# A change to a kernel

A Trainium2 kernel in raw Bass for eight cores. Each change is traced through the code before it is run; then its result is given, and at the end why.

## The inputs

From the reference program:

~~~python
kernel_name = 'mk_adj_resnorm_d2_adj_256_ad6de9'
~~~

The reference program's inputs, by name, type and shape, before any split over the cores:

~~~text
x: float32 [16, 1024, 256]
adj: float32 [16, 1024, 1024]
L0_gnn_W1: float32 [5, 256, 512]
L0_gnn_b1: float32 [5, 512]
L0_gnn_W2: float32 [5, 512, 256]
L0_gnn_b2: float32 [5, 256]
L0_gnn_fusion_w: float32 [5]
L1_gnn_w_se: float32 [3, 256]
L1_gnn_b_se: float32 [3]
L1_gnn_conv1_w: float32 [256, 256, 1]
L1_gnn_bn1_g: float32 [256]
L1_gnn_bn1_b: float32 [256]
L1_gnn_bn1_m: float32 [256]
L1_gnn_bn1_v: float32 [256]
L1_gnn_conv2_w: float32 [256, 256, 17]
L1_gnn_bn2_g: float32 [256]
L1_gnn_bn2_b: float32 [256]
L1_gnn_bn2_m: float32 [256]
L1_gnn_bn2_v: float32 [256]
L1_gnn_w_msg: float32 [256, 256]
L1_gnn_b_msg: float32 [256]
L1_gnn_w_ih: float32 [768, 512]
L1_gnn_b_ih: float32 [768]
L1_gnn_w_hh: float32 [768, 256]
L1_gnn_b_hh: float32 [768]
~~~

## The kernel

This version passes the check below. Parts that the changes do not touch are left out, as marked.

~~~python
from contextlib import ExitStack
import numpy as np
import concourse.bass as bass
from concourse import mybir
P = 128
NCORES = 8
NB, N, D = 16, 1024, 256
B = NB // NCORES
DC = D // P
NT = N // P
H2 = N // 2
DH = 512
# ... lines 13 to 17 left out
GP = 32
GR = B * GP
TAPS, PAD = 17, 8
NPAIR = (TAPS + 1) // 2
PQ = (N + 2 * PAD) // 4
HQ = PQ + 2
EPS = 1e-5
# ... lines 25 to 37 left out
    def sem(self, name):
        return self.ctx.enter_context(self.nc.semaphore(f"{self.tag}_{name}"))
# ... lines 40 to 42 left out
    def sb(self, name, shape, dt=F32):
        at = self.end
        self.end += -(-4 * int(np.prod(shape[1:])) // 32) * 32
        assert self.end <= self.limit, (name, self.end - self.limit)
        return self.nc.alloc_sbuf_tensor_at(name, shape, dt, offset=at)
class Shared:
    pass
def products(nc, out, pairs, start=True, stop=True):
    last = None
    steps = [(a, b) for ah, al, bh, bl in pairs for a, b in ((ah, bh), (ah, bl), (al, bh))]
    for k, (a, b) in enumerate(steps):
        last = nc.tensor.matmul(out, a, b, start=start and k == 0, stop=stop and k == len(steps) - 1)
    return last
def whole_program(nc, t):
    with ExitStack() as ctx:
        m = Space(nc, ctx, "f")
        TAP_BYTES = 4 * DC * NPAIR * D
        STREAM_BYTES = 4 * 2 * DC * 2 * PQ
        SLOTS = 3
        at = [-(-nc.sbuf_base // 32) * 32]
# ... lines 63 to 67 left out
        xhi = f.xhi = x_place.sb("xhi", [P, B, DC, N], F32R)
        xlo = f.xlo = x_place.sb("xlo", [P, B, DC, N], F32R)
# ... lines 70 to 72 left out
        f.ylo = pair_place.sb("ylo", [P, DC, B, N], F32R)
        w2_place = Region(nc, pair_place.end - 4 * DC * B * N, TAP_BYTES)
        f.even, f.odd = region(TAP_BYTES), region(TAP_BYTES)
        even = Region(nc, f.even.end, TAP_BYTES).sb("even", [P, DC, NPAIR, D])
        odd = Region(nc, f.odd.end, TAP_BYTES).sb("odd", [P, DC, NPAIR, D])
        f.taps = region(4 * 4 * DC * 3 * D)
# ... lines 79 to 88 left out
        Dhi = Region(nc, f.stream_hi[0].end, SLOTS * STREAM_BYTES).sb("Dhi", [P, SLOTS, 2 * DC, 2, PQ], F32R)
        Dt = Region(nc, f.stream_lo[0].end, SLOTS * STREAM_BYTES).sb("Dt", [P, SLOTS, 2 * DC, 2, PQ])
        Dlo = Region(nc, f.stream_lo[0].end, SLOTS * STREAM_BYTES).sb("Dlo", [P, SLOTS, 2 * DC, 2, PQ], F32R)
# ... lines 92 to 106 left out
        A = g.sb("A", [GR, NG, GR])
# ... lines 108 to 110 left out
        wmax, wsum, wrec = [g.sb(n, [GR, 1]) for n in ("wmax", "wsum", "wrec")]
# ... lines 112 to 122 left out
        stats = g.sb("stats", [P, B, NT, 6])
        mv = g.sb("mv", [P, B, NT, 2])
        mark = g.sb("mark", [P, 1])
        veps, rstd, negmean, offset = [g.sb(n, [P, B, NT]) for n in ("veps", "rstd", "negmean", "offset")]
# ... lines 127 to 130 left out
        scale = f.spare.sb("scale", [P, 2, DC])
        shift = f.spare.sb("shift", [P, 2, DC])
        minus_scale = f.spare.sb("minus_scale", [P, DC])
        half = f.half = f.spare.sb("half", [P, B * NT])
# ... lines 135 to 146 left out
        wl = m.sem("taps_loaded")
        hset = m.sem("half_set")
        pads = m.sem("pads_zeroed")
# ... lines 150 to 156 left out
        gm = m.sem("group_multiplied")
# ... lines 158 to 177 left out
        gs = m.sem("pairs_summed")
        outer_r = m.sem("outer_taps_summed")
        mid_r = m.sem("inner_taps_ready")
        wh = m.sem("tap_hi_ready")
        wo = m.sem("tap_lo_ready")
        pr = m.sem("P_ready")
        dr0 = m.sem("D_first_half_ready")
        dr = m.sem("D_ready")
        dh = m.sem("D_hi_ready")
        dl = m.sem("D_lo_ready")
        c2 = m.sem("conv2_multiplied")
        mr0 = m.sem("M_first_ready")
# ... lines 190 to 196 stand in the diff
        ADDS = {0: (0,), 3: (1,), 1: (0, 1), 2: (0, 1)}
        START = {j: [(0, 0), (1, 1), (0, 3)] for j in (0, 1, 2)} | {3: [(1, 0), (0, 2), (1, 3)]}
        LAST_USE = [max(n for n, sm in enumerate(SUMS) if sm[2] == k) for k in range(ND)]
        OPS = [(n, odd, co) for n, sm in enumerate(SUMS) if n > 1 for odd in ADDS[sm[1]] for co in range(DC)]
        OPS_TO = [sum(o[0] <= n for o in OPS) for n in range(NS)]
        STREAM_AT = {LAST_USE[k - SLOTS] + 1: k for k in range(SLOTS, ND)}
        DW = PQ - 1
# ... lines 204 to 215 left out
        def taps(c, i):
            if c == 1:
                return pairs[:].rearrange("p c k n -> p (c k) n")[:, i::3, :]
            return (even, odd)[c // 2][:].rearrange("p c k n -> p (c k) n")[:, i::3, :]
# ... lines 220 to 222 left out
        FILLS = [(w[0], int(w[1])) for w in "U0 U1 T0 U2 U3 U4 H0 H1 S0 H2 S1 O0 H3 S2 O1 H4 S3 O2 S4 O3 O4".split()]
        ACT_FILLS = [w for w in FILLS if w[0] in "UHS"]
# ... lines 225 to 228 left out
        def h_bank(e, c):
            return pY[2 + c] if e % 2 else pH[c]
# ... lines 231 to 237 stand in the diff
            def _(sp):
                def load_x(e):
                    q, nh = e % 2, 1 - e // 2
                    sp.dma_start(x1[:, q, 4 * nh:4 * nh + 4, :], t["x"][q][:, 4 * nh:4 * nh + 4, :]).then_inc(x_ld[e], 16)
                sp.dma_start(x0T[:], t["l0_xT"]).then_inc(ld, 16)
# ... lines 243 to 258 left out
                nodes_early, nodes_late = nodes_sync(sp)
# ... lines 260 to 262 left out
            def _(pool):
# ... lines 264 to 269 left out
                def rstd_of(ph):
                    bs, ks = PHASES[ph]
                    at = (slice(None), slice(bs[0], bs[-1] + 1), slice(ks[0], ks[-1] + 1))
                    pool.wait_ge(vep, 2 * ph + 2)
                    h = half[:, 0:len(bs) * len(ks)].rearrange("p (b k) -> p b k", b=len(bs))
# ... lines 275 to 302 stand in the diff
                rstd_of(0)
                pool.wait_ge(chain, 1)
                nc.gpsimd.tensor_tensor(bnp[:].rearrange("p a c -> p (a c)"), scale[:].rearrange("p a c -> p (a c)"),
# ... lines 306 to 327 stand in the diff
                def taps_high(n):
                    src, inner = tap_source(n)
                    if n == 1:
                        act.wait_ge(gs, 1)
# ... lines 332 to 337 left out
                def scale_x(ph):
                    act.wait_ge(rst, 2 * ph + 2)
                    for b, k in PHASE_TILES[ph]:
                        nc.scalar.activation(x1[:, b, k, :], x1[:, b, k, :], ACT.Identity, scale=rstd[:, b, k:k + 1],
                                             bias=offset[:, b, k:k + 1]).then_inc(x1r, 1)
# ... lines 343 to 455 left out
            def _(v):
# ... lines 457 to 463 left out
                def norm(ph):
                    bs, ks = PHASES[ph]
                    at = (slice(None), slice(bs[0], bs[-1] + 1), slice(ks[0], ks[-1] + 1))
                    for b, k in PHASE_TILES[ph]:
                        nc.vector.bn_stats(stats[:, b, k, :], x1[:, b, k, :]).then_inc(bst, 1)
                    v.wait_ge(bst, TILES_TO[ph])
                    nc.vector.memset(mark[:, :], 0.0)
                    for b, k in PHASE_TILES[ph]:
                        nc.vector.bn_aggr(mv[:, b, k, :], stats[:, b, k, :]).then_inc(bag, 1)
                    v.wait_ge(bag, TILES_TO[ph])
                    nc.vector.tensor_scalar(veps[at], mv[at + (1,)], EPS, None, ALU.add).then_inc(vep, 1)
                    nc.vector.tensor_scalar(negmean[at], mv[at + (0,)], -1.0, None, ALU.mult).then_inc(vep, 1)
# ... lines 476 to 485 left out
                def low_x(e):
                    bs, cols = span(e)
# ... lines 488 to 491 left out
                def bias_out(k):
# ... lines 493 to 495 left out
                    nc.vector.tensor_tensor(pre[:, k % 2], bank_of("O", k)[0:GP, :].rearrange("p (b d) -> p b d", b=B),
                                            b2[:, k, :].unsqueeze(1).to_broadcast([GP, B, D]), ALU.add).then_inc(orr, 1)
                def add_out(k):
                    if k == 0:
                        return
                    v.wait_ge(ar, k + 1)
# ... lines 502 to 507 stand in the diff
                        v.wait_ge(mid_r, 2 * a + 1)
                    else:
                        v.wait_ge(outer_r, a + 1)
                        v.wait_ge(wo, 4 * a + 2)
                    nc.vector.tensor_tensor(taps(c, 1 if minus else 2), taps(c, 0), taps(c, 1),
                                            ALU.subtract if minus else ALU.add).then_inc(mid_r, 1)
# ... lines 514 to 521 left out
                def stream(k):
                    c, j, a = PS[k // 3], k % 3, k % SLOTS
                    to = Dt[:, a]
# ... lines 525 to 532 left out
                    S = h4[:, :, 1::2, :] if c == 1 else Pt[:, :, :, :]
                    lo, hi = slice(0, DW), slice(1, DW + 1)
                    if k >= SLOTS:
                        v.wait_ge(c2, DC * (LAST_USE[k - SLOTS] + 1))
                    if k == 0:
                        for i in range(DC):
                            v.wait_ge(hr, DC * (NU - 1) + i + 1)
# ... lines 540 to 550 stand in the diff
                        nc.vector.tensor_tensor(to[:, :, 0, lo], S[:, :, 1, lo], S[:, :, 0, hi], ALU.add)
                        nc.vector.tensor_tensor(to[:, :, 1, lo], S[:, :, 0, hi], S[:, :, 1, hi], ALU.add).then_inc(dr, 1)
                    else:
                        nc.vector.tensor_tensor(to[:, :, 0, lo], S[:, :, 0, hi], S[:, :, 1, lo], ALU.subtract)
                        nc.vector.tensor_tensor(to[:, :, 1, lo], S[:, :, 1, hi], S[:, :, 0, hi], ALU.subtract).then_inc(dr, 1)
                def y_part(co, p, odd):
                    return y[:, co, :, :].rearrange("p b (w r) -> p b w r", r=4)[:, :, :, 2 * odd + p]
                def sums(n, ops=slice(None)):
# ... lines 559 to 563 left out
                    to = Y0 if c == 0 else M0
                    for odd, co in [(odd, co) for odd in ADDS[j] for co in range(DC)][ops]:
                        at = OPS.index((n, odd, co))
# ... lines 567 to 581 left out
                def add_up(p, co):
                    v.wait_ge(yi, B * co + B)
                    v.wait_ge(sr, OPS_TO[7 if p == 0 else 3])
                    for odd in range(2):
                        view = y_part(co, p, odd)
                        ins = nc.vector.scalar_tensor_tensor(
# ... lines 588 to 606 stand in the diff
                link(nc.vector.tensor_reduce(deg[:, :], A[:], axis=AX, op=ALU.add))
                link(nc.vector.tensor_scalar(deg0[:, :], deg[:, :], 0.0, None, ALU.is_equal))
                link(nc.vector.tensor_tensor(dsafe[:, :], deg[:, :], deg0[:, :], ALU.add))
                link(nc.vector.tensor_scalar(dhave[:, :], deg0[:, :], -1.0, 1.0, ALU.mult, ALU.add))
                link(nc.vector.tensor_reduce(wrec[:, :], fw, axis=AX, op=ALU.max))
                nc.vector.tensor_scalar(wmax[:, :], wrec[:, :], -1.0, None, ALU.mult).then_inc(wm, 1)
# ... lines 613 to 649 left out
                nc.vector.tensor_tensor(taps(1, 0), taps(0, 0), taps(2, 0), ALU.add).then_inc(gs0, 1)
# ... lines 651 to 654 left out
                low_x(4)
# ... lines 656 to 666 stand in the diff
                    if n > 2:
# ... lines 668 to 670 left out
                    if n == NS - 2:
                        operands(0, 0)
                    if 1 <= n < NS - 1:
                        taps_low(n + 1)
                    if n == NS - 3:
# ... lines 676 to 681 stand in the diff
                        inner_taps(n // 4, 1)
                    if n == 2:
                        nodes_early()
                    if n == NS - 2:
                        operands(0, 1)
                    if n >= NS - 2:
# ... lines 688 to 700 left out
            def _(pe):
# ... lines 702 to 733 left out
                def bank_free(step, k):
                    fill = FILLS.index((step, k))
                    if fill >= 4:
                        await_read(*FILLS[fill - 4])
# ... lines 738 to 763 left out
                        ins = nc.tensor.matmul(bank_of("S", k)[0:GR, 0:D], hT[:, k, e, :], w2[k][:, e, :],
                                               start=e == 0, stop=e == HC - 1)
# ... lines 766 to 816 left out
                multiply_s, multiply_rows, dist, multiply_msg, nodes_late = nodes_tensor(pe)
# ... lines 818 to 829 left out
def nodes_stage(nc, t, m, f):
    SR = 12
    LR = 16
    XK = 2 * DC
    BT = NT // 2
    xhi, xlo, y, half = f.xhi, f.xlo, f.y, f.half
# ... lines 836 to 842 left out
    rows = f.spare.sb("rows", [LR, 6])
    stats = f.spare.sb("n_stats", [P, BT, 6])
    mv = f.spare.sb("n_mv", [P, BT, 2])
    mark = f.spare.sb("n_mark", [P, 1])
    veps = f.spare.sb("n_veps", [P, BT])
    rstd = f.spare.sb("n_rstd", [P, BT])
    offset = f.spare.sb("n_offset", [P, BT])
    gbias = f.spare.sb("gbias", [P, 2, 3 * DC])
    rz_bias = f.spare.sb("rz_bias", [P, 2 * DC])
# ... lines 852 to 854 left out
    msgh = f.even.sb("msgh", [P, NT, D], F32R)
    msgl = f.even.sb("msgl", [P, NT, D], F32R)
    mt_ = f.h.sb("mt", [P, 2, 2 * D])
    ss_place = Region(nc, f.h.end, 2 * 4 * H2)
    ss = f.h.sb("ss", [SK, 2, H2])
    outt = ss_place.sb("outt", [P, BT, D])
# ... lines 861 to 872 stand in the diff
    z1 = f.stream_hi[0].sb("z1", [P, H2])
    stage_c = Region(nc, f.stream_lo[1].end, 2 * 4 * W3)
    mhi = f.stream_lo[1].sb("mhi", [P, 2, DC, H2], F32R)
    stage_a = Region(nc, f.stream_hi[1].end, 2 * 4 * W3)
    chi = f.stream_hi[1].sb("chi", [P, 2, DC, H2], F32R)
# ... lines 878 to 880 left out
    mlo = f.stream_lo[2].sb("mlo", [P, 2, DC, H2], F32R)
    places = [r.sb(f"wstg{k}", [P, W3])[:, :] for k, r in enumerate((stage_a, stage_a, stage_c, stage_c, stage_b, stage_b))]
    wihh = f.taps.sb("wihh", [P, XK, 3 * D], F32R)
    wihl = f.taps.sb("wihl", [P, XK, 3 * D], F32R)
    whhh = f.sums.sb("whhh", [P, DC, 3 * D], F32R)
    whhl = f.sums.sb("whhl", [P, DC, 3 * D], F32R)
    xu = f.sums.sb("xu", [P, DC, H2])
    pN, pG, pP, pD = f.pY[0:2], f.pY[2:4], f.pT, f.pH
    zz = (z0, z1)
# ... lines 890 to 893 left out
    wo = m.sem("n_weights_lo")
    bs = m.sem("n_biases_summed")
    hs = m.sem("n_constants_set")
    ch_r = m.sem("n_xcT_hi_ready")
    cl_r = m.sem("n_xcT_lo_ready")
# ... lines 899 to 904 left out
    vt_r = m.sem("n_rows_partial")
    lr_r = m.sem("n_LR_ready")
# ... lines 907 to 914 left out
    ah_r = m.sem("n_A_hi_ready")
    alo_r = m.sem("n_A_lo_ready")
# ... lines 917 to 919 left out
    g_m = m.sem("n_gate_multiplied")
    hid_r = m.sem("n_hidden_halved")
    r_r = m.sem("n_r_tanh")
    z_r = m.sem("n_z_tanh")
    t_r = m.sem("n_r_hidden")
    na_r = m.sem("n_n_arg")
# ... lines 926 to 928 left out
    u_r = m.sem("n_x_minus_n")
    v_r = m.sem("n_z_share")
    res_r = m.sem("n_residual_ready")
    tp_m = m.sem("n_residual_transposed")
    g_s = m.sem("n_stats_ready")
    g_a = m.sem("n_mean_var_ready")
    g_v = m.sem("n_var_eps_ready")
# ... lines 936 to 941 stand in the diff
    WTS = ([(t["w_se"], wse[:], wseh[:], wsel[:])]
           + [(t["w_msg"][:, k, :], wmstg[:, k, :], wmh[:, k, :], wml[:, k, :]) for k in range(DC)]
           + [(src, place, hi, lo) for (src, hi, lo), place in zip(gate_weights, places)])
    NW, NM = len(WTS), 1 + DC
    wl = [m.sem(f"n_weights_staged{n}") for n in range(NW)]
    def first(n):
        return n == 0
    STEPS = 2 * NT
    FIRST_GATE = range(NM, NM + DC)
    GATE_AT = {1: NM + 2, 2: NM + 3, 4: NM + 4, 5: NM + 5}
    FILL = [("hid", 0), ("hid", 1), ("r", 0), ("r", 1), ("in", 0), ("in", 1), ("z", 0), ("z", 1)]
# ... lines 953 to 958 stand in the diff
    def half_of(g):
        b, h = divmod(g, 2)
        return b, h, slice(h * H2, (h + 1) * H2)
    def sync(sp):
# ... lines 963 to 970 left out
        def store(g, half):
            b, h, _sl = half_of(g)
            at = slice(half * 2, half * 2 + 2)
            sp.wait_ge(o_r, BT * g + 2 * half + 2)
            sp.dma_start(t["out"][b][:, BT * h + 2 * half:BT * h + 2 * half + 2, :], outt[:, at, :]).then_inc(o_st, 16)
# ... lines 976 to 995 left out
        def late():
# ... lines 997 to 1007 left out
            sp.wait_ge(f.multiplied, DC * f.NS)
            for n in range(NM + 2 * DC, NW):
# ... lines 1010 to 1048 stand in the diff
            _s, place, hi, _l = WTS[n]
            act.wait_ge(wl[n], 16)
            nc.scalar.copy(hi, place).then_inc(wh, 1)
# ... lines 1052 to 1078 left out
        def hi_A(b, n):
            act.wait_ge(a_r, STEPS * b + n + 1)
            if first(b) and n == 0:
                act.wait_ge(f.multiplied, DC * (f.NS - 2))
            if n >= 3:
                act.wait_ge(av, STEPS * b + n - 2)
            elif not first(b):
# ... lines 1086 to 1097 stand in the diff
                act.wait_ge(g_m, NF * (2 * (b - 1) + h + 1))
            for c in range(DC):
                nc.scalar.copy(mhi[:, h, c, :], pN[c][:, :]).then_inc(nh_r, 1)
        def halve_hidden(g, c):
            act.wait_ge(g_m, NF * g + c + 1)
# ... lines 1103 to 1107 left out
        def tanh_r(g, c):
# ... lines 1109 to 1111 left out
            nc.scalar.activation(rn[:, c, :], pG[c][:, :], ACT.Tanh, scale=0.5, bias=rz_bias[:, c:c + 1]).then_inc(r_r, 1)
        def tanh_n(g, c):
            act.wait_ge(na_r, 2 * g + c + 1)
            nc.scalar.activation(rn[:, c, :], rn[:, c, :], ACT.Tanh, bias=gbias[:, 0, 2 * DC + c:2 * DC + c + 1]).then_inc(n_r, 1)
        def tanh_z(g, c):
            act.wait_ge(g_m, NF * g + 6 + c + 1)
# ... lines 1118 to 1130 stand in the diff
            for n in range(STEPS):
                g = block_at(b, n)
                if n + 3 < STEPS:
                    exps(b, n + 3)
                if n + 2 < STEPS:
# ... lines 1136 to 1151 left out
                if n == STEPS - 1:
                    hi_n(b, 1)
                    if nxt:
                        exps(b + 1, 0)
                        exps(b + 1, 1)
# ... lines 1157 to 1164 stand in the diff
                hi_msg(b + 1, 1)
                hi_A(b + 1, 1)
                exps(b + 1, 2)
        def early():
            for n in range(NM):
                weights_high(n)
# ... lines 1171 to 1181 stand in the diff
            _s, place, hi, lo = WTS[n]
            v.wait_ge(wh, n + 1)
            nc.vector.tensor_tensor(lo, place, hi.bitcast(F32), ALU.subtract).then_inc(wo, 1)
        def operands(b, h):
# ... lines 1186 to 1199 stand in the diff
                v.wait_ge(s_r, 2 * b + h + 1)
                if not first(b):
                    v.wait_ge(v_m, 2 * b - 1 + h)
                nc.vector.tensor_tensor(ss[SQ:SQ + SR, h, :], ss[0:SR, h, :], ss[0:SR, h, :], ALU.mult).then_inc(s2_r, 1)
        def low_msg(b, k):
# ... lines 1205 to 1211 left out
            if k:
# ... lines 1213 to 1215 left out
                nc.vector.scalar_tensor_tensor(low, mt_[:, (k - 1) % 2, :], 0.0, high,
                                               ALU.max, ALU.subtract).then_inc(mg_l, 1)
        def mask(b, n):
# ... lines 1219 to 1224 stand in the diff
                nc.vector.tensor_tensor(mlo[:, h, c, :], pN[c][:, :], mhi[:, h, c, :].bitcast(F32), ALU.subtract).then_inc(nl_r, 1)
        def gate_biases():
            v.wait_ge(gb, 32)
            nc.vector.tensor_tensor(rz_bias[:, :], gbias[:, 0, 0:2 * DC], gbias[:, 1, 0:2 * DC], ALU.add).then_inc(bs, 1)
            nc.vector.tensor_scalar(hid_bias[:, :], gbias[:, 1, 2 * DC:3 * DC], 0.5, None, ALU.mult)
            v.wait_ge(bs, 1)
            nc.vector.tensor_scalar(rz_bias[:, :], rz_bias[:, :], 0.5, None, ALU.mult).then_inc(bs, 1)
        def sum_x(g):
            b, _h, sl = half_of(g)
# ... lines 1234 to 1245 left out
        def mix(g):
# ... lines 1247 to 1250 left out
            nc.vector.tensor_tensor(wsum[:, :, :], xu[:, :, :], rn[:, :, :], ALU.add).then_inc(w_r, 1)
            v.wait_ge(w_r, g + 1)
            nc.vector.tensor_tensor(xu[:, :, :], xu[:, :, :], rn[:, :, :], ALU.subtract).then_inc(u_r, 1)
        def update(g, c):
            v.wait_ge(z_r, 2 * g + c + 1)
            v.wait_ge(u_r, g + 1)
# ... lines 1257 to 1275 stand in the diff
                sum_x(g)
            if kind == "r":
                r_times_hidden(g, c)
            if kind == "in":
# ... lines 1280 to 1293 stand in the diff
                    last_sums(n)
                if first(b) and n == 7:
# ... lines 1296 to 1302 left out
                if n == NT - 1:
                    low_n(b, 0)
                if n == STEPS - 1:
                    low_n(b, 1)
                    if nxt:
# ... lines 1308 to 1314 stand in the diff
                    mean_offset(g - 1)
# ... lines 1316 to 1321 left out
                weights_low(n)
# ... lines 1323 to 1336 stand in the diff
            if first(b):
                pe.wait_ge(wo, NM)
                pe.wait_ge(ld, 48)
            for h in range(2):
                sl = slice(h * H2, (h + 1) * H2)
# ... lines 1342 to 1368 left out
        def gather(b, n):
# ... lines 1370 to 1376 left out
            for c in range(DC):
                cs = slice(c * P, (c + 1) * P)
                ins = products(nc, pN[c][:, :], [(msgh[:, k, cs], msgl[:, k, cs], Ahi[:, a], Alo[:, a])],
                               start=k == 0, stop=k == NT - 1)
            ins.then_inc(av, 1)
        def bank_free(g, kind, c):
            if kind == "hid" and g:
                pe.wait_ge(z_r, 2 * (g - 1) + c + 1)
            if kind == "r":
                pe.wait_ge(hid_r, 2 * g + c + 1)
            if kind == "in":
# ... lines 1388 to 1421 stand in the diff
        def body(b):
            nxt = b + 1 < B
            for n in range(STEPS):
                g = block_at(b, n)
# ... lines 1426 to 1432 stand in the diff
                    transpose_out(g - 1)
# ... lines 1434 to 1448 left out
                    multiply_msg(b + 1, pair)
# ... lines 1450 to 1460 stand in the diff
          "l0_w2", "l0_b2", "conv1_w", "conv2_w", "bn", "w_ih", "w_hh", "w_msg", "w_se", "b_se", "sel",
          "rows", "b_ih", "b_hh", "b_msg"]
def build(nc, t):
    whole_program(nc, t)
def constants():
# ... lines 1466 to 1468 left out
    for g, idx in enumerate(GROUPS):
        for q in range(B):
            rows = GP * q + np.array(idx)
# ... lines 1472 to 1477 left out
    rows = np.zeros((16, 6), np.float32)
# ... lines 1479 to 1481 left out
    rows[14, 0] = rows[15, 1] = 1
    rows[[0, 1, 2, 6, 7, 8], 3] = 2
    rows[[3, 4, 5, 9, 10, 11], 4] = 2
    rows[12, 3] = rows[13, 4] = 1
# ... lines 1486 to 1491 left out
    def rep(v, rows=P):
# ... lines 1493 to 1525 left out
    for core in range(NCORES):
# ... lines 1527 to 1537 left out
~~~

## The check

Each version is built for the chip and then run in the instruction-level simulator with its race detector on. The run must end, and the outputs must be finite and agree with the reference within bounds. A version can fail by a data race, a semaphore race, a deadlock, NaN or inf, wrong values, a read of memory that it has not written, or a refusal by the build. The simulator fills memory that was never written with NaN and refuses most reads of bytes that still belong to an earlier tile. The race detector takes semaphore waits and drains, with what follows from them, as order. Queue order serves between TensorE's matmuls and transposes, except in the row-tile case below; on another engine it does not order a compute instruction's write after an earlier compute instruction's read, whatever the distance. It also counts as data races, when nothing orders them, two engines on one PSUM bank and 32-partition quadrant, reads included; two matmuls from different row tiles of one tiling mode into one bank and quadrant; and two Pool instructions in which different Q7 cores both read or both write the same 16 partitions, the cores being counted from each operand's start partition. A wait on an engine's compute instruction covers its earlier compute instructions. Most reads of SBUF or PSUM bytes last written under another tensor's name are refused, padding included.

## Change 1, to the kernel above

~~~diff
--- before.py
+++ after.py
@@ -190,7 +190,6 @@
         sr = m.sem("sums_ready")
         yi = m.sem("y_set")
         ya = m.sem("y_added")
-        yr = m.sem("y_ready")
         PS = (1, 0, 2)
         SUMS = [(c, j, 3 * a + max(0, k - 1)) for a, c in enumerate(PS) for k, j in enumerate((0, 3, 1, 2))]
         NS, ND = len(SUMS), 9
@@ -231,7 +230,7 @@
         def all_groups(x):
             return x[:, :].unsqueeze(2).to_broadcast([GR, NG, GR])
         f.NS, f.ND, f.pY, f.pT, f.pH, f.ident = NS, ND, pY, pT, pH, ident
-        f.taps_split, f.multiplied, f.streams, f.y_added, f.y_ready = wo, c2, dr, ya, yr
+        f.taps_split, f.multiplied, f.streams, f.y_added, f.y_summed, f.Y_SUMS = wo, c2, dr, ya, sr, OPS_TO[NS - 1]
         nodes_sync, nodes_gpsimd, nodes_scalar, nodes_vector, nodes_tensor = nodes_stage(nc, t, m, f)
         with nc.Block() as block:
             @block.sync
@@ -275,28 +274,6 @@
                     nc.gpsimd.tensor_tensor(rstd[at], veps[at], h, ALU.pow).then_inc(rst, 1)
                     pool.wait_ge(rst, 2 * ph + 1)
                     nc.gpsimd.tensor_tensor(offset[at], negmean[at], rstd[at], ALU.mult).then_inc(rst, 1)
-                def outer_taps(a):
-                    c = PS[a]
-                    if a == 0:
-                        pool.wait_ge(gs, 1)
-                    pool.wait_ge(wo, 4 * a + 1)
-                    nc.gpsimd.tensor_tensor(taps(c, 0), taps(c, 0), taps(c, 2), ALU.add).then_inc(outer_r, 1)
-                def sum_pairs():
-                    pool.wait_ge(wl, 32 * DC)
-                    pool.wait_ge(pads, 1)
-                    pool.wait_ge(gm, len(ACT_FILLS))
-                    for i in (2, 1):
-                        nc.gpsimd.tensor_tensor(taps(1, i), taps(0, i), taps(2, i), ALU.add).then_inc(gs, 1)
-                def low_d(k):
-                    a = k % SLOTS
-                    for i in range(DC):
-                        pool.wait_ge(dh, DC * k + i + 1)
-                        ch = slice(2 * i, 2 * i + 2)
-                        nc.gpsimd.tensor_tensor(Dlo[:, a, ch, :, 0:DW], Dt[:, a, ch, :, 0:DW],
-                                                Dhi[:, a, ch, :, 0:DW].bitcast(F32), ALU.subtract).then_inc(dl, 1)
-                def set_y(co, b):
-                    nc.gpsimd.tensor_tensor(y[:, co, b, :], xhi[:, b, co, :].bitcast(F32), xlo[:, b, co, :].bitcast(F32),
-                                            ALU.add).then_inc(yi, 1)
                 nodes_early, nodes_late = nodes_gpsimd(pool)
                 pool.wait_ge(dve, 5)
                 nc.gpsimd.tensor_tensor(dpow[:, :], dsafe[:, :], ghalf[:, :], ALU.pow).then_inc(pw, 1)
@@ -306,22 +283,7 @@
                                         half[:, 0:2 * DC], ALU.pow).then_inc(pows, 1)
                 for ph in range(1, 4):
                     rstd_of(ph)
-                sum_pairs()
-                outer_taps(0)
-                for k in range(1, SLOTS):
-                    low_d(k)
-                for n in range(NS):
-                    if n in (3, 7):
-                        outer_taps((n + 1) // 4)
-                    if n in STREAM_AT:
-                        if STREAM_AT[n] == ND - 1:
-                            nodes_early()
-                        low_d(STREAM_AT[n])
-                    if n == 5:
-                        pool.wait_ge(wo, 4)
-                        for co in range(DC):
-                            for b in range(B):
-                                set_y(co, b)
+                nodes_early()
                 nodes_late()
             @block.scalar
             def _(act):
@@ -502,6 +464,24 @@
                     if k > 1:
                         v.wait_ge(fr_g, k - 1)
                     nc.vector.tensor_tensor(fused[:, :, :], fused[:, :, :], act2[:, k % 2], ALU.add).then_inc(fr_g, 1)
+                def sum_pairs(i):
+                    nc.vector.tensor_tensor(taps(1, i), taps(0, i), taps(2, i), ALU.add).then_inc(gs, 1)
+                def outer_taps(a):
+                    c = PS[a]
+                    if a == 0:
+                        v.wait_ge(gs, 1)
+                    v.wait_ge(wo, 4 * a + 1)
+                    nc.vector.tensor_tensor(taps(c, 0), taps(c, 0), taps(c, 2), ALU.add).then_inc(outer_r, 1)
+                def low_d(k):
+                    a = k % SLOTS
+                    for i in range(DC):
+                        v.wait_ge(dh, DC * k + i + 1)
+                        ch = slice(2 * i, 2 * i + 2)
+                        nc.vector.tensor_tensor(Dlo[:, a, ch, :, 0:DW], Dt[:, a, ch, :, 0:DW],
+                                                Dhi[:, a, ch, :, 0:DW].bitcast(F32), ALU.subtract).then_inc(dl, 1)
+                def set_y(co, b):
+                    nc.vector.scalar_tensor_tensor(y[:, co, b, :], xhi[:, b, co, :].bitcast(F32), shift[:, 1, co:co + 1],
+                                                   xlo[:, b, co, :].bitcast(F32), ALU.add, ALU.add).then_inc(yi, 1)
                 def inner_taps(a, minus):
                     c = PS[a]
                     if minus:
@@ -540,11 +520,7 @@
                             ch = slice(2 * i, 2 * i + 2)
                             nc.vector.tensor_tensor(to[:, ch, :, lo], S[:, ch, :, lo], S[:, ch, :, hi],
                                                     ALU.subtract).then_inc((dr0, dr)[i], 1)
-                        for i in range(DC):
-                            v.wait_ge(dh, i + 1)
-                            ch = slice(2 * i, 2 * i + 2)
-                            nc.vector.tensor_tensor(Dlo[:, 0, ch, :, lo], to[:, ch, :, lo], Dhi[:, 0, ch, :, lo].bitcast(F32),
-                                                    ALU.subtract).then_inc(dl, 1)
+                        low_d(0)
                     elif j == 0:
                         nc.vector.tensor_tensor(to[:, :, :, lo], S[:, :, :, lo], S[:, :, :, hi], ALU.subtract).then_inc(dr, 1)
                     elif j == 1:
@@ -588,19 +564,9 @@
                             view, (Y0, M0)[p][:, co, odd, :].rearrange("p (b w) -> p b w", b=B), scale[:, 1, co:co + 1], view,
                             ALU.mult, ALU.add)
                     ins.then_inc(ya, 1)
-                def relu_y(b, co):
-                    v.wait_ge(ya, 2 * DC)
-                    v.wait_ge(sr, OPS_TO[NS - 1])
-                    nc.vector.tensor_scalar(y[:, co, b, :], y[:, co, b, :], shift[:, 1, co:co + 1], 0.0,
-                                            ALU.add, ALU.max).then_inc(yr, 1)
                 def last_sums(n):
                     if n < 4:
                         sums(NS - 1, slice(n, n + 1))
-                    if n in (4, 5):
-                        relu_y(0, n - 4)
-                    if n == 9:
-                        for co in range(DC):
-                            relu_y(1, co)
                 v.wait_ge(gl, 16)
                 link(nc.vector.tensor_tensor(A[:], adj0.unsqueeze(1).to_broadcast([GR, NG, GR]), gmask, ALU.mult))
                 link(nc.vector.tensor_tensor(A[:], A[:], geye, ALU.add))
@@ -656,11 +622,16 @@
                 taps_low(0)
                 v.wait_ge(pads, 3)
                 stream(0)
+                sum_pairs(2)
                 v.wait_ge(gs, 1)
                 taps_low(1)
+                sum_pairs(1)
+                outer_taps(0)
                 v.wait_ge(gs, 2)
                 for k in range(1, SLOTS):
                     stream(k)
+                for k in range(1, SLOTS):
+                    low_d(k)
                 inner_taps(0, 0)
                 inner_taps(0, 1)
                 for n in range(NS):
@@ -676,6 +647,14 @@
                         square_s(0)
                     if n in STREAM_AT:
                         stream(STREAM_AT[n])
+                    if n in (3, 7):
+                        outer_taps((n + 1) // 4)
+                    if n in STREAM_AT:
+                        low_d(STREAM_AT[n])
+                    if n == 5:
+                        for co in range(DC):
+                            for b in range(B):
+                                set_y(co, b)
                     if n in (4, 8):
                         inner_taps(n // 4, 0)
                     if n in (5, 9):
@@ -861,12 +840,14 @@
     vhi = f.h.sb("vhi", [LR, H2])
     vlo = f.h.sb("vlo", [LR, H2])
     vt_place = Region(nc, f.h.end, 2 * 4 * H2)
-    vt = f.h.sb("vt", [LR, 2, H2])
+    vt_early = f.h.sb("vt", [LR, 2, H2])
     wsum = vt_place.sb("wsum", [P, DC, H2])
     Lr = f.p.sb("Lr", [LR, N], F32R)
     Rr = f.p.sb("Rr", [LR, N], F32R)
     adj = f.odd.sb("adj", [P, 4, H2])
     E = f.odd.sb("E", [P, 4, H2])
+    vt_late = [r.sb(f"vt_late{k}", [LR, H2]) for k, r in enumerate((f.even, f.odd))]
+    vt = [[vt_early[:, k, :] for k in range(2)], [p[:, :] for p in vt_late]]
     Ahi = f.stream_lo[0].sb("Ahi", [P, 3, H2], F32R)
     z0 = f.stream_lo[0].sb("z0", [P, H2])
     Alo = f.stream_hi[0].sb("Alo", [P, 3, H2], F32R)
@@ -936,6 +917,7 @@
     g_p = m.sem("n_rstd_ready")
     g_o = m.sem("n_offset_ready")
     o_r = m.sem("n_out_ready")
+    o_v = m.sem("n_last_out_ready")
     o_st = m.sem("n_out_stored")
     gate_weights = [(t["w_ih"][:, k, :], wihh[:, k, :], wihl[:, k, :]) for k in range(XK)]
     gate_weights[DC:DC] = [(t["w_hh"][:, k, :], whhh[:, k, :], whhl[:, k, :]) for k in range(DC)]
@@ -953,6 +935,11 @@
     NF = len(FILL)
     COLS = {"r": 0, "z": D, "hid": 2 * D, "in": 2 * D}
     NBLK = 2 * B
+    AT_STEP = ((0, 1), (2,), (3,), (4,), (5,), (6,), (), (7,))
+    LAST = NBLK - 1
+    HB = H2 // 2
+    def out_bank(g, k):
+        return pD[0][:, 0:D] if (g, k) == (LAST, BT - 1) else pP[k // 2][:, k % 2 * D:(k % 2 + 1) * D]
     def block_at(b, n):
         g = 2 * b - 1 + n // NT
         return g if g >= 0 else None
@@ -1010,39 +997,31 @@
                 stage(n)
             for b in range(B):
                 body(b)
-            for g in range(NBLK - 2, NBLK):
-                for half in range(2):
-                    store(g, half)
-            sp.wait_ge(o_st, 16 * 2 * NBLK)
+            for half in range(2):
+                store(LAST - 1, half)
+            store(LAST, 0)
+            for k in range(2, BT):
+                sp.wait_ge((o_r, o_v)[k - 2], (BT * LAST + 3, 1)[k - 2])
+                sp.dma_start(t["out"][B - 1][:, BT + k:BT + k + 1, :], outt[:, k:k + 1, :]).then_inc(o_st, 16)
+            sp.wait_ge(o_st, 16 * (2 * NBLK + 1))
         return early, late
     def gpsimd(pool):
         def early():
             pool.wait_ge(f.streams, f.ND)
             nc.gpsimd.memset(ss[:, :, :], 0.0).then_inc(hs, 1)
-        def split_c(b, h):
-            pool.wait_ge(ch_r, 2 * b + h + 1)
-            at = slice(h * H2, (h + 1) * H2)
-            nc.gpsimd.tensor_tensor(f.ylo[:, :, b, at], y[:, :, b, at], chi[:, h].bitcast(F32), ALU.subtract).then_inc(cl_r, 1)
-        def low_A(b, n):
-            pool.wait_ge(ah_r, STEPS * b + n + 1)
-            a = n % 3
-            nc.gpsimd.tensor_tensor(Alo[:, a], E[:, n % 4], Ahi[:, a].bitcast(F32),
-                                    ALU.subtract).then_inc(alo_r, 1)
-        def rstd_of(g):
-            pool.wait_ge(g_v, g + 1)
-            nc.gpsimd.tensor_tensor(rstd[:, :], veps[:, :], half[:, 0:BT], ALU.pow).then_inc(g_p, 1)
+        def rstd_of(g, half_block=0, at=slice(0, BT)):
+            pool.wait_ge(g_v, g + half_block + 1)
+            nc.gpsimd.tensor_tensor(rstd[:, at], veps[:, at], half[:, at], ALU.pow).then_inc(g_p, 1)
         def body(b):
             for n in range(STEPS):
-                low_A(b, n)
-                if n in (7, 11):
-                    split_c(b, n // 11)
                 if n % NT == 5 and not first(b):
                     rstd_of(block_at(b, n) - 1)
         def late():
             for b in range(B):
                 body(b)
-            rstd_of(NBLK - 2)
-            rstd_of(NBLK - 1)
+            rstd_of(LAST - 1)
+            rstd_of(LAST, 0, slice(0, 2))
+            rstd_of(LAST, 1, slice(2, BT))
         return early, late
     def scalar(act):
         def weights_high(n):
@@ -1086,12 +1065,13 @@
                 act.wait_ge(av, STEPS * b)
             nc.scalar.copy(Ahi[:, n % 3], E[:, n % 4]).then_inc(ah_r, 1)
         def hi_c(b, h):
-            act.wait_ge(f.y_ready, DC * (b + 1))
+            act.wait_ge(f.y_added, 2 * DC)
+            act.wait_ge(f.y_summed, f.Y_SUMS)
             if first(b):
                 act.wait_ge(wo, NM + DC)
             else:
                 act.wait_ge(g_m, NF * (2 * (b - 1) + h + 1))
-            nc.scalar.copy(chi[:, h], y[:, :, b, h * H2:(h + 1) * H2]).then_inc(ch_r, 1)
+            nc.scalar.activation(chi[:, h], y[:, :, b, h * H2:(h + 1) * H2], ACT.Relu).then_inc(ch_r, 1)
         def hi_n(b, h):
             act.wait_ge(av, 16 * b + 8 * h + 8)
             if not first(b):
@@ -1118,13 +1098,20 @@
             if g:
                 act.wait_ge(v_r, 2 * (g - 1) + c + 1)
             nc.scalar.activation(zz[c][:, :], pG[c][:, :], ACT.Tanh, scale=0.5, bias=rz_bias[:, DC + c:DC + c + 1]).then_inc(z_r, 1)
+        def tanh_last_z(part, c):
+            act.wait_ge(g_m, NF * LAST + 6 + 2 * part + c + 1)
+            if part == 0:
+                act.wait_ge(v_r, 2 * (LAST - 1) + c + 1)
+            cols = slice(part * HB, (part + 1) * HB)
+            nc.scalar.activation(zz[c][:, cols], (pN, pG)[part][c][:, 0:HB], ACT.Tanh, scale=0.5,
+                                 bias=rz_bias[:, DC + c:DC + c + 1]).then_inc(z_r, 1)
         gate_part = {"hid": halve_hidden, "r": tanh_r, "in": tanh_n, "z": tanh_z}
-        def norm(g):
-            act.wait_ge(g_o, g + 1)
+        def norm(g, half_block=0, tiles=range(BT)):
+            act.wait_ge(g_o, g + half_block + 1)
             if g:
                 act.wait_ge(o_st, 16 * 2 * g)
-            for k in range(BT):
-                nc.scalar.activation(outt[:, k, :], pP[k // 2][:, k % 2 * D:(k % 2 + 1) * D], ACT.Identity,
+            for k in tiles:
+                nc.scalar.activation(outt[:, k, :], out_bank(g, k), ACT.Identity,
                                      scale=rstd[:, k:k + 1], bias=offset[:, k:k + 1]).then_inc(o_r, 1)
         def body(b):
             nxt = b + 1 < B
@@ -1157,8 +1144,9 @@
                         hi_msg(b + 1, 0)
                         hi_A(b + 1, 0)
                 if g is not None:
-                    kind, c = FILL[n % NT]
-                    gate_part[kind](g, c)
+                    for i in AT_STEP[n % NT]:
+                        kind, c = FILL[i]
+                        gate_part[kind](g, c)
                 if n % NT == 6 and not first(b):
                     norm(g - 1)
             if nxt:
@@ -1171,11 +1159,16 @@
         def late():
             for b in range(B):
                 body(b)
-            for i, (kind, c) in enumerate(FILL):
-                gate_part[kind](NBLK - 1, c)
+            for i, (kind, c) in enumerate(FILL[:6]):
+                gate_part[kind](LAST, c)
                 if i == 4:
-                    norm(NBLK - 2)
-            norm(NBLK - 1)
+                    norm(LAST - 1)
+            for c in range(DC):
+                tanh_last_z(0, c)
+            tanh_last_z(1, 0)
+            norm(LAST, 0, range(2))
+            tanh_last_z(1, 1)
+            norm(LAST, 1, range(2, 3))
         return early, bias_s, hi_rows, exps, hi_msg, hi_A, weights_high, FIRST_GATE, late
     def vector(v):
         def weights_low(n):
@@ -1186,14 +1179,14 @@
             sl = slice(h * H2, (h + 1) * H2)
             v.wait_ge(vh_r, 2 * b + h + 1)
             nc.vector.tensor_tensor(vlo[:, :], pP[h][0:LR, :], vhi[:, :], ALU.subtract).then_inc(vl_r, 1)
-            nc.vector.tensor_scalar(vt[:, 0, :], vhi[:, :], rows[:, 0:1], rows[:, 2:3], ALU.mult, ALU.add).then_inc(vt_r, 1)
-            nc.vector.tensor_scalar(vt[:, 1, :], vhi[:, :], rows[:, 3:4], rows[:, 5:6], ALU.mult, ALU.add).then_inc(vt_r, 1)
+            nc.vector.tensor_scalar(vt[b][0], vhi[:, :], rows[:, 0:1], rows[:, 2:3], ALU.mult, ALU.add).then_inc(vt_r, 1)
+            nc.vector.tensor_scalar(vt[b][1], vhi[:, :], rows[:, 3:4], rows[:, 5:6], ALU.mult, ALU.add).then_inc(vt_r, 1)
             v.wait_ge(vl_r, 2 * b + h + 1)
             v.wait_ge(vt_r, 4 * b + 2 * h + 2)
             if not first(b):
                 v.wait_ge(d_m, 16 * b)
-            nc.vector.scalar_tensor_tensor(Lr[:, sl], vlo[:, :], rows[:, 1:2], vt[:, 0, :], ALU.mult, ALU.add).then_inc(lr_r, 1)
-            nc.vector.scalar_tensor_tensor(Rr[:, sl], vlo[:, :], rows[:, 4:5], vt[:, 1, :], ALU.mult, ALU.add).then_inc(lr_r, 1)
+            nc.vector.scalar_tensor_tensor(Lr[:, sl], vlo[:, :], rows[:, 1:2], vt[b][0], ALU.mult, ALU.add).then_inc(lr_r, 1)
+            nc.vector.scalar_tensor_tensor(Rr[:, sl], vlo[:, :], rows[:, 4:5], vt[b][1], ALU.mult, ALU.add).then_inc(lr_r, 1)
             v.wait_ge(lr_r, 4 * b + 2 * h + 2)
         def square_s(b):
             for h in range(2):
@@ -1219,6 +1212,16 @@
             v.wait_ge(e_r, STEPS * b + n + 1)
             v.wait_ge(al[n % 4], 64 * b + 16 * (n // 4) + 16)
             nc.vector.tensor_tensor(E[:, n % 4], E[:, n % 4], adj[:, n % 4], ALU.mult).then_inc(a_r, 1)
+        def low_A(b, n):
+            v.wait_ge(ah_r, STEPS * b + n + 1)
+            a = n % 3
+            nc.vector.tensor_tensor(Alo[:, a], E[:, n % 4], Ahi[:, a].bitcast(F32),
+                                    ALU.subtract).then_inc(alo_r, 1)
+        def split_c(b, h):
+            v.wait_ge(ch_r, 2 * b + h + 1)
+            at = slice(h * H2, (h + 1) * H2)
+            nc.vector.scalar_tensor_tensor(f.ylo[:, :, b, at], y[:, :, b, at], 0.0, chi[:, h].bitcast(F32),
+                                           ALU.max, ALU.subtract).then_inc(cl_r, 1)
         def low_n(b, h):
             for c in range(DC):
                 v.wait_ge(nh_r, 4 * b + 2 * h + c + 1)
@@ -1257,19 +1260,33 @@
             nc.vector.scalar_tensor_tensor(xu[:, c, :], zz[c][:, :], 1.0, xu[:, c, :], ALU.add, ALU.mult).then_inc(v_r, 1)
             v.wait_ge(v_r, 2 * g + c + 1)
             nc.vector.scalar_tensor_tensor(wsum[:, c, :], xu[:, c, :], 0.5, wsum[:, c, :], ALU.mult, ALU.add).then_inc(res_r, 1)
-        def statistics(g):
-            for k in range(BT):
+        def update_last(part, c):
+            cols = slice(part * HB, (part + 1) * HB)
+            done = 2 * LAST + 2 * part + c + 1
+            v.wait_ge(z_r, done)
+            v.wait_ge(u_r, LAST + 1)
+            nc.vector.scalar_tensor_tensor(xu[:, c, cols], zz[c][:, cols], 1.0, xu[:, c, cols], ALU.add, ALU.mult).then_inc(v_r, 1)
+            v.wait_ge(v_r, done)
+            nc.vector.scalar_tensor_tensor(wsum[:, c, cols], xu[:, c, cols], 0.5, wsum[:, c, cols],
+                                           ALU.mult, ALU.add).then_inc(res_r, 1)
+        def statistics(g, tiles=range(BT)):
+            for k in tiles:
                 v.wait_ge(tp_m, 2 * g + k // 2 + 1)
-                nc.vector.bn_stats(stats[:, k, :], pP[k // 2][:, k % 2 * D:(k % 2 + 1) * D]).then_inc(g_s, 1)
-            v.wait_ge(g_s, BT * g + BT)
+                nc.vector.bn_stats(stats[:, k, :], out_bank(g, k)).then_inc(g_s, 1)
+            v.wait_ge(g_s, BT * g + tiles[-1] + 1)
             nc.vector.memset(mark[:, :], 0.0)
-            for k in range(BT):
+            for k in tiles:
                 nc.vector.bn_aggr(mv[:, k, :], stats[:, k, :]).then_inc(g_a, 1)
-            v.wait_ge(g_a, BT * g + BT)
-            nc.vector.tensor_scalar(veps[:, :], mv[:, :, 1], EPS, None, ALU.add).then_inc(g_v, 1)
-        def mean_offset(g):
-            v.wait_ge(g_p, g + 1)
-            nc.vector.scalar_tensor_tensor(offset[:, :], mv[:, :, 0], -1.0, rstd[:, :], ALU.mult, ALU.mult).then_inc(g_o, 1)
+            v.wait_ge(g_a, BT * g + tiles[-1] + 1)
+            at = slice(tiles[0], tiles[-1] + 1)
+            nc.vector.tensor_scalar(veps[:, at], mv[:, at, 1], EPS, None, ALU.add).then_inc(g_v, 1)
+        def mean_offset(g, half_block=0, at=slice(0, BT)):
+            v.wait_ge(g_p, g + half_block + 1)
+            nc.vector.scalar_tensor_tensor(offset[:, at], mv[:, at, 0], -1.0, rstd[:, at], ALU.mult, ALU.mult).then_inc(g_o, 1)
+        def norm_last():
+            k = BT - 1
+            nc.vector.tensor_scalar(outt[:, k, :], out_bank(LAST, k), mv[:, k, 0:1], rstd[:, k:k + 1],
+                                    ALU.subtract, ALU.mult).then_inc(o_v, 1)
         def gate_step(g, i):
             kind, c = FILL[i]
             if i == 0:
@@ -1280,14 +1297,20 @@
                 arg_n(g, c)
             if i == 6:
                 mix(g)
-            if kind == "z":
+            if kind == "z" and g != LAST:
                 update(g, c)
         def body(b, last_sums):
             nxt = b + 1 < B
             for n in range(STEPS):
                 g = block_at(b, n)
+                if n == 0:
+                    low_A(b, 0)
                 if n + 3 < STEPS:
                     mask(b, n + 3)
+                if n + 1 < STEPS:
+                    low_A(b, n + 1)
+                if n in (7, 11):
+                    split_c(b, n // 11)
                 if n in (1, 2, 3) and not first(b):
                     low_msg(b, n + 1)
                 if first(b):
@@ -1308,7 +1331,8 @@
                         low_msg(b + 1, 0)
                         mask(b + 1, 0)
                 if g is not None:
-                    gate_step(g, n % NT)
+                    for i in AT_STEP[n % NT]:
+                        gate_step(g, i)
                 if n % NT == 4 and not first(b):
                     statistics(g - 1)
                 if n % NT == 5 and not first(b):
@@ -1323,14 +1347,21 @@
         def late(last_sums):
             for b in range(B):
                 body(b, last_sums)
-            for i in range(NF):
-                gate_step(NBLK - 1, i)
+            for i in range(NF - 1):
+                gate_step(LAST, i)
                 if i == 2:
-                    statistics(NBLK - 2)
+                    statistics(LAST - 1)
                 if i == 3:
-                    mean_offset(NBLK - 2)
-            statistics(NBLK - 1)
-            mean_offset(NBLK - 1)
+                    mean_offset(LAST - 1)
+            for c in range(DC):
+                update_last(0, c)
+            statistics(LAST, range(2))
+            update_last(1, 0)
+            mean_offset(LAST, 0, slice(0, 2))
+            update_last(1, 1)
+            statistics(LAST, range(2, BT))
+            mean_offset(LAST, 1, slice(2, BT))
+            norm_last()
         return early, square_s, operands, low_msg, mask, weights_low, FIRST_GATE, late
     def tensor(pe):
         def multiply_s(b):
@@ -1388,34 +1419,49 @@
                 pe.wait_ge(r_r, 2 * g + c + 1)
             if kind == "z":
                 pe.wait_ge(na_r, 2 * g + c + 1)
-        def gate(g, i):
+        def gate(g, i, own=True, nmp_too=True):
             b, h, sl = half_of(g)
             kind, c = FILL[i]
             cs = slice(COLS[kind] + c * P, COLS[kind] + (c + 1) * P)
             if first(g) and i == 0:
                 pe.wait_ge(wo, NW)
-            bank_free(g, kind, c)
+            if own:
+                bank_free(g, kind, c)
             xs = [(whhh[:, k, cs], whhl[:, k, cs], xhi[:, b, k, sl], xlo[:, b, k, sl]) for k in range(DC)]
             conv = [(wihh[:, k, cs], wihl[:, k, cs], chi[:, h, k, :], f.ylo[:, k, b, sl]) for k in range(DC)]
             nmp = [(wihh[:, DC + k, cs], wihl[:, DC + k, cs], mhi[:, h, k, :], mlo[:, h, k, :]) for k in range(DC)]
             if kind == "hid":
                 products(nc, pG[c][:, :], xs).then_inc(g_m, 1)
                 return
-            if kind != "in":
+            if own and kind != "in":
                 products(nc, pG[c][:, :], xs, stop=False)
             if i == 2:
                 pe.wait_ge(cl_r, 2 * b + h + 1)
-            products(nc, pG[c][:, :], conv, start=kind == "in", stop=False)
+            if own:
+                products(nc, pG[c][:, :], conv, start=kind == "in", stop=False)
             if i == 2:
                 pe.wait_ge(nl_r, 4 * b + 2 * h + 2)
-            products(nc, pG[c][:, :], nmp, start=False).then_inc(g_m, 1)
-        def transpose_out(g):
-            pe.wait_ge(res_r, 2 * g + 2)
+            if nmp_too:
+                products(nc, pG[c][:, :], nmp, start=False).then_inc(g_m, 1)
+        def last_z(part, c):
+            b, h, _sl = half_of(LAST)
+            cs = slice(COLS["z"] + c * P, COLS["z"] + (c + 1) * P)
+            own = slice(part * HB, (part + 1) * HB)
+            sl = slice(h * H2 + part * HB, h * H2 + (part + 1) * HB)
+            if part == 1:
+                pe.wait_ge(na_r, 2 * LAST + c + 1)
+            products(nc, (pN, pG)[part][c][:, 0:HB],
+                     [(whhh[:, k, cs], whhl[:, k, cs], xhi[:, b, k, sl], xlo[:, b, k, sl]) for k in range(DC)]
+                     + [(wihh[:, k, cs], wihl[:, k, cs], chi[:, h, k, own], f.ylo[:, k, b, sl]) for k in range(DC)]
+                     + [(wihh[:, DC + k, cs], wihl[:, DC + k, cs], mhi[:, h, k, own], mlo[:, h, k, own])
+                        for k in range(DC)]).then_inc(g_m, 1)
+        def transpose_out(g, half_block=0, tiles=range(BT)):
+            pe.wait_ge(res_r, 2 * g + 2 * half_block + 2)
             if g:
                 pe.wait_ge(o_r, BT * g)
-            for k in range(BT):
+            for k in tiles:
                 for c in range(DC):
-                    ins = nc.tensor.transpose(pP[k // 2][:, k % 2 * D + c * P:k % 2 * D + (c + 1) * P],
+                    ins = nc.tensor.transpose(out_bank(g, k)[:, c * P:(c + 1) * P],
                                               wsum[:, c, k * P:(k + 1) * P], f.ident[:, :])
                 if k % 2:
                     ins.then_inc(tp_m, 1)
@@ -1426,7 +1472,10 @@
                 if n and n + 3 < STEPS:
                     dist(b, n + 3)
                 if g is not None:
-                    gate(g, n % NT)
+                    for i in AT_STEP[n % NT]:
+                        gate(g, i, own=i != 7)
+                    if n % NT == 6:
+                        gate(g, 7, nmp_too=False)
                 if n % NT == 4 and not first(b):
                     if n == 4:
                         pe.wait_ge(mg_t, 4 * b + 4)
@@ -1450,11 +1499,16 @@
         def late():
             for b in range(B):
                 body(b)
-            for i in range(NF):
-                gate(NBLK - 1, i)
+            for i in range(6):
+                gate(LAST, i)
                 if i == 2:
-                    transpose_out(NBLK - 2)
-            transpose_out(NBLK - 1)
+                    transpose_out(LAST - 1)
+            for part in range(2):
+                for c in range(DC):
+                    last_z(part, c)
+                if part:
+                    transpose_out(LAST, 0, range(2))
+            transpose_out(LAST, 1, range(2, BT))
         return multiply_s, multiply_rows, dist, multiply_msg, late
     return sync, gpsimd, scalar, vector, tensor
 INPUTS = ["x", "adjT", "l0_xT", "l0_small", "ident", "l0_w1", "l0_b1",
~~~

### Trace

1. The diff, in order.
- `yr` is removed; `y_summed`/`Y_SUMS` are exported.
- Pool loses `outer_taps`, `sum_pairs`, `low_d` and `set_y`. DVE gains them, with `shift` folded into `set_y`; `relu_y` goes.
- `vt` becomes two early views plus `vt_late0/1` in `f.even`/`f.odd`.
- New `o_v`, `AT_STEP`, `LAST`, `HB` and `out_bank` (tile 3 of block 3 in `pD[0]`).
- SP splits the last stores.
- `low_A` and `split_c` move to DVE; `hi_c` applies Relu.
- The last z gate is split into two column halves over `pN` and `pG`, with split statistics, offset, norm and transposes.
- PE splits gate 7 over steps 6 and 7.

2. Space for `vt_late`. TAP_BYTES = 4\*2\*9\*256 = 18432. `msgh` + `msgl` = 8192 + 8192 = 16384, and `vt_late0` adds 2048, which gives 18432. `adj` + `E` + `vt_late1` also gives 18432. Both fit exactly as far as the printed allocations go. `vt[b][0]` is written by `tensor_scalar` before its read, under its own name, with `v.wait_ge(vt_r, 4 * b + 2 * h + 2)`. The h=1 rewrite follows `v.wait_ge(lr_r, ...)`. ACT's old tap reads precede the ACT instruction behind `vh_r`. Closed.

3. Taps on DVE. Is the self-order complete? `sum_pairs(2)` raises gs to 1, and `v.wait_ge(gs, 1)` follows. `taps_low(1)` needs ACT's `taps_high(1)`, which needs gs 1 and not gs 2, so gs makes no cycle. `outer_taps(0)` waits gs 1 and wo 1. `inner_taps(0, 0)` waits outer_r 1 and wo 2, after gs 2. At n=3 `outer_taps(1)` waits wo 5; `taps_low(4)` ran earlier in that trip and is the fifth. At n=7 wo 9 comes from `taps_low(8)`. Pool's removed wait on wl was also needed by the `gs0` add, which reads `taps(0, 0)` and `taps(2, 0)`; that add's own guards are left out. pads 3 is waited before `sum_pairs(2)`.

4. `low_d(1)` and `low_d(2)` now stand before `inner_taps(0, ·)`. Could ACT split the inner taps before D slots 1 and 2? ACT's order there is left out. A cycle would need `taps_high(2)` ahead of the D copies; nothing printed shows that. The reuse of a `Dt` slot is held by `c2`, and the matmul behind it needed `dl`.

5. `set_y` at n=5. Pool had waited wo 4. DVE has already waited wo 5 in `outer_taps(1)` at n=3, so it is covered. `yi` rises co-major, matching `B * co + B`. The value is x + shift, then scale\*conv is added, and Relu follows: the same function. `hi_c` waits both `y_added` 2\*DC and all sums. `split_c` computes max(y, 0) − chi after `ch_r`. Its operands are all SBUF, its inputs fp32, one start quadrant.

6. Does `split_c` at DVE n=7 close a loop with `hi_c`? `hi_c` needs sums done at DVE n=3. In the earlier version it needed a relu from DVE n=5, which followed `mask(8)` and so ACT's `exps(8)` at step 5. Thus `hi_c(0, ·)` stands after that, and the sums are already queued earlier. For b=1, h=1 it needs g_m 16, finished at PE n=7, before DVE n=11. Closed.

7. `low_A(b, n + 1)` on DVE step n. `hi_A(n + 1)` needs av n−1 for n+1 ≥ 3, that is gather(n−2), which needs `low_A(n - 2)`, done at step n−3. At b=0, step 2: `low_A(3)` needs gather(0), and DVE has not yet run `last_sums(2)`. Does gather(0) need the last sums? It writes `pN = pY[0:2]`. The wait lines of `gather` and the conv bank choice are left out. If the last conv result stands in the other pair, `pG`, there is no cycle. This remains the weakest point. `Alo` reuse is ordered by av through `ah_r`.

8. `AT_STEP`. Gates 0,1 | 2 | 3 | 4 | 5 | 6 | none | 7. `mix(g)` now runs at step 5, over `wsum` that the transposes of g−1 read. `statistics(g - 1)` at step 4 waits tp_m up to 2(g−1)+2, so the reads are finished. Block 0's mix comes at b=0, n=13, where an old `vt` on the same bytes could clash; `vt_late` removes that.

9. Gate 7 in two parts. Step 6 opens `pG[1]` with the first start and stop=False; step 7 adds nmp with start=False. `na_r` 2g+2 from DVE step 4 frees the bank. PE work between them goes to other banks: `gather` uses `pN` and `dist` uses `pD`. The Trainium skill's PSUM page says first_mm clears only its own bank and quadrants, so other groups do not disturb this sum.

10. Last z. Part 0 writes `pN[c]`, whose readers `hi_n` and `low_n` finished before nl_r 8, waited at gate 2. Part 1 writes `pG[c]` after na_r 7/8. g_m runs 31..34, which matches 24+6+2part+c+1. z_r, v_r and res_r run 7..10, matching `done`. Columns 0:256 are tiles 0,1; the first transposes wait res_r 8, the second 10. Operand slices use `own` for chi/mhi and absolute `sl` for x and ylo. Correct.

11. Statistics and counts. The first half has tp_m 7, g_s and g_a 14, g_v 4, g_p 4, g_o 4. The second has tp_m 8, 16, 16, 5, 5, 5. `veps`, `rstd` and `offset` halves are disjoint, and norm(2)'s reads precede o_r 12, which PE waits before tp_m 7.

12. Could the tail cycle? ACT does z(1,0), then norm tiles 0,1 (g_o 4), then z(1,1). DVE does update(1,0) (z_r 9), offset (g_o 4), update(1,1) (z_r 10). PE issues all z products before its transposes. No cycle.

13. `norm_last` on DVE writes `outt[:, 3]` with no o_st wait. Has store(2,1) finished? ACT waits o_st 96 in `norm(LAST, 0, ...)`, before `tanh_last_z(1, 1)`, whose z_r 10 DVE waits. That is transitive order. It reads `pD[0]` while ACT reads `pP[1]`: different banks. (x−mean)\*rstd needs rstd, waited through g_p 5.

14. Stores. o_r reaches 15 and o_v 1. The o_st total is 16\*(6+3) = 144 = 16\*(2\*4+1). ACT's second wait of 96 was already met before store(3,0) could issue.

15. Pool's `nodes_early` still waits all 9 of `dr`, so the streams' reads of h are done before the memset of `ss`.

16. No printed line shows a fault. The riskiest new access is `norm_last`'s write of `outt`, closed by z_r 10 behind ACT's o_st wait. The remaining doubt is a deadlock through `low_A` or `low_d` against unseen ACT and PE order. The forecast is that the version passes.

Verdict before the run: it passes the check (chance of passing: 80 in 100).

### Result

The version passed the check. It also gave the right result on a Trainium2 chip.

## Why change 1 passed

A near version failed with a data race:

~~~text
RaceCondition: Single-core race (core 0)
WRITE(vt_140) without proper synchronization with prior op WRITE(wsum_141) which is DVE instruction #273, but this WRITE is only synchronized with DVE instructions through #272.
Prior Instruction I-1497 : DVE TensorScalarPtr wait:S[f_n_z_share]>=1 out=[dt.float32@wsum_141_set:[[1024, 128], [1, 512]]] in=[dt.float32@xu_165_set:[[1024, 128], [1, 512]], 0.5, dt.float32@wsum_141_set:[[1024, 128], [1, 512]]] op0=AluOpType.mult reverse0=False op1=AluOpType.add reverse1=False apply_transpose=False is_tensor_scalar_addr=False is_scalar_tensor_tensor=True is_tensor_tensor_scan=False negate_second_output=False  update:S[f_n_residual_ready]++1
[cut]
~~~

From that version to this one (the hunks that bear on the fault; 5 others are left out):

~~~diff
--- before.py
+++ after.py
@@ -841,5 +841,5 @@
     vlo = f.h.sb("vlo", [LR, H2])
     vt_place = Region(nc, f.h.end, 2 * 4 * H2)
-    vt = f.h.sb("vt", [LR, 2, H2])
+    vt_early = f.h.sb("vt", [LR, 2, H2])
     wsum = vt_place.sb("wsum", [P, DC, H2])
     Lr = f.p.sb("Lr", [LR, N], F32R)
@@ -847,4 +847,6 @@
     adj = f.odd.sb("adj", [P, 4, H2])
     E = f.odd.sb("E", [P, 4, H2])
+    vt_late = [r.sb(f"vt_late{k}", [LR, H2]) for k, r in enumerate((f.even, f.odd))]
+    vt = [[vt_early[:, k, :] for k in range(2)], [p[:, :] for p in vt_late]]
     Ahi = f.stream_lo[0].sb("Ahi", [P, 3, H2], F32R)
     z0 = f.stream_lo[0].sb("z0", [P, H2])
@@ -1176,12 +1180,12 @@
             v.wait_ge(vh_r, 2 * b + h + 1)
             nc.vector.tensor_tensor(vlo[:, :], pP[h][0:LR, :], vhi[:, :], ALU.subtract).then_inc(vl_r, 1)
-            nc.vector.tensor_scalar(vt[:, 0, :], vhi[:, :], rows[:, 0:1], rows[:, 2:3], ALU.mult, ALU.add).then_inc(vt_r, 1)
-            nc.vector.tensor_scalar(vt[:, 1, :], vhi[:, :], rows[:, 3:4], rows[:, 5:6], ALU.mult, ALU.add).then_inc(vt_r, 1)
+            nc.vector.tensor_scalar(vt[b][0], vhi[:, :], rows[:, 0:1], rows[:, 2:3], ALU.mult, ALU.add).then_inc(vt_r, 1)
+            nc.vector.tensor_scalar(vt[b][1], vhi[:, :], rows[:, 3:4], rows[:, 5:6], ALU.mult, ALU.add).then_inc(vt_r, 1)
             v.wait_ge(vl_r, 2 * b + h + 1)
             v.wait_ge(vt_r, 4 * b + 2 * h + 2)
             if not first(b):
                 v.wait_ge(d_m, 16 * b)
-            nc.vector.scalar_tensor_tensor(Lr[:, sl], vlo[:, :], rows[:, 1:2], vt[:, 0, :], ALU.mult, ALU.add).then_inc(lr_r, 1)
-            nc.vector.scalar_tensor_tensor(Rr[:, sl], vlo[:, :], rows[:, 4:5], vt[:, 1, :], ALU.mult, ALU.add).then_inc(lr_r, 1)
+            nc.vector.scalar_tensor_tensor(Lr[:, sl], vlo[:, :], rows[:, 1:2], vt[b][0], ALU.mult, ALU.add).then_inc(lr_r, 1)
+            nc.vector.scalar_tensor_tensor(Rr[:, sl], vlo[:, :], rows[:, 4:5], vt[b][1], ALU.mult, ALU.add).then_inc(lr_r, 1)
             v.wait_ge(lr_r, 4 * b + 2 * h + 2)
         def square_s(b):
~~~

The place most easily broken is the scratch of `operands`. `vt_place = Region(nc, f.h.end, 2 * 4 * H2)` puts `wsum` on the bytes of the early `vt`. Once the gates run, DVE writes `wsum` in `mix` and `update`, while `operands(1, h)` for the next batch writes `vt`. In the near version `vt[:, 0, :]` served both batches. Its message reports WRITE(vt_140) unsynchronized with the DVE write of `wsum_141`, the `res_r` instruction (`f_n_residual_ready`), synchronized only through #272. Both are on DVE, but queue order is not completion there, and no wait on `res_r` stood between them.

Here `vt = [[vt_early[:, k, :] for k in range(2)], [p[:, :] for p in vt_late]]` sends batch 1 to `vt_late0` and `vt_late1` in `f.even` and `f.odd`, behind `msgh`/`msgl` and `adj`/`E`. Batch 0 still uses the early bytes, before any `wsum` write; its last reads are covered by `v.wait_ge(lr_r, 4 * b + 2 * h + 2)`. The rule comes from the check's statement on queue order and from the message.

The same diff moves tile 3 of the last half block to `pD[0]` through `out_bank`. ACT's `norm(LAST, 1, range(2, 3))` and DVE's `norm_last` are ordered by nothing between them, and both would otherwise read bank `pP[1]`. No run shows that collision.

The trace in hindsight. The forecast was right. Steps 2 and 8 decided it: separate bytes for the late `vt`, and a clash seen on the old ones. Step 13 closed the bank question.

Step 8 is right: `AT_STEP` puts gate 6 at index 5 and `block_at(0, 13)` gives 0. `gate_step` runs `mix(0)` and then `update(0, 0)` in that same step, and the write that the message names is the `res_r` write of `update`; the write of `mix` is already covered by its wait on `w_r`.

Step 14 is right too: store(3,0) needs o_r 14 from the first `norm` of the last block, which has itself waited for o_st 96. The second `norm` may execute its wait after store(3,0) has issued, but its count was reached before.

Steps 3, 4, 6 and 7 rested on left-out lines; the pass settles their deadlock doubts.

To carry over. When reordering work on VectorE moves scratch writes near writes to another tensor on the same bytes, look for a completion wait between the two or give the later use its own bytes, since queue order alone does not count there.
